# A change to a kernel

A Trainium2 kernel in raw Bass for eight cores. Each change is traced through the code before it is run; then its result is given, and at the end why.

## The inputs

From the reference program:

~~~python
kernel_name = 'mk_seq_preln_d1_jaxref_1024_9df861'
~~~

The reference program's inputs, by name, type and shape, before any split over the cores:

~~~text
L0_attn_x: float32 [4, 4096, 1024]
L0_attn_W_qkv: float32 [3072, 1024]
L0_attn_conv_w: float32 [3072, 1, 4]
L0_attn_W_z: float32 [1024, 1024]
L0_attn_W_b: float32 [16, 1024]
L0_attn_W_a: float32 [16, 1024]
L0_attn_dt_bias: float32 [16]
L0_attn_A_log: float32 [16]
L0_attn_W_out: float32 [1024, 1024]
L0_ffn_G1_R: float32 [1, 32, 4, 32]
L0_ffn_G2_R: float32 [4, 16, 1, 16]
L0_ffn_G1_I: float32 [1, 32, 4, 32]
L0_ffn_G2_I: float32 [4, 16, 1, 16]
L0_ffn_bias_real: float32 [512]
L0_ffn_bias_imag: float32 [512]
~~~

## The kernel

This version passes the check below. Parts that the changes do not touch are left out, as marked.

~~~python
import numpy as np
import contextlib
import concourse.bass as bass
import concourse.mybir as mybir
F32 = mybir.dt.float32
BF16 = mybir.dt.bfloat16
AF = mybir.ActivationFunctionType
ALU = mybir.AluOpType
H, HD, D, CDIM = 16, 64, 1024, 3072
TT = 512
SPLIT = 5
MASKNEG = -57344.0
NW, NB, NK, NR = 6, 6, 3, 4
# ... lines 14 to 70 left out
        sel=sel, mask32=mask32, sufm=sufm,
        bones=bones, bonesq=bones * 0.004096,
        bones32=bones32.reshape(128, 256),
        i128=np.eye(128, dtype=np.float32),
        stc=stc, mvc=mvc.reshape(73, 1024),
        biasri=np.concatenate([br, bi]).reshape(1, 1024),
        g1=g1cols(f("L0_ffn_G1_R"), f("L0_ffn_G1_I")),
        g2=g2rows(f("L0_ffn_G2_R"), f("L0_ffn_G2_I")),
        gsel=np.tile(np.eye(8, dtype=np.float32), (8, 1)),
    )
    common = {k: np.ascontiguousarray(v, dtype=np.float32) for k, v in common.items()}
    in_maps = []
    for core in range(8):
        b, half = core // 2, core % 2
        m = dict(common)
        m["x"] = np.ascontiguousarray(x[b])
        m["half"] = np.array([[half]], np.int32)
        in_maps.append(m)
    return in_maps
K_, V_, Q_, Z_ = 8, 16, 0, 24
class Plan:
    def __init__(self, npre, nown):
        self.npre, self.nown = npre, nown
        self.nt = npre + nown
        self.uses = []
        for u in range(self.nt):
            self.uses += [(u, K_ + i) for i in range(8)]
            for i in range(8):
                self.uses += [(u, V_ + i), (u, Q_ + i), (u, Z_ + i)] if self.own(u) else [(u, V_ + i)]
        self.duses = [k for k in self.uses if k[1] < 24]
        self.wpos = {k: i for i, k in enumerate(self.uses)}
        self.dpos = {k: i for i, k in enumerate(self.duses)}
        self.wfirst, self.wload, self.wkept, self.wscr = [], [], [], {}
        n32, n16, nst = [0] * NW, [0] * NW, [0] * NW
        for i, (u, cc) in enumerate(self.uses):
            sl = i % NW
            self.wkept.append(16 * nst[sl])
            first = cc not in self.wscr
            self.wfirst.append(first)
            if first:
                n32[sl] += 1
                nst[sl] += 1
                self.wscr[cc] = (f"wkeep{sl}", 16 * nst[sl])
                self.wload.append((f"wload32_{sl}", 16 * n32[sl]))
            else:
                n16[sl] += 1
                self.wload.append((f"wload{sl}", 16 * n16[sl]))
        self.kept_all = [(f"wkeep{sl}", 16 * nst[sl]) for sl in range(NW)]
        self.diags = []
        for u, cc in self.duses:
            if cc not in self.diags:
                self.diags.append(cc)
        self.evac, self.kept_halo = {}, {}
        nv = na = 0
        for i, (u, cc) in enumerate(self.duses):
            self.kept_halo[(u, cc)] = i // 2 + 1
            if i % 2 == 1:
                na += 1
                self.evac[(u, cc)] = ("a_pre", na)
            else:
                nv += 1
                self.evac[(u, cc)] = ("v_pre", nv)
        self.bank = {}
    def own(self, u):
        return self.npre <= u < self.nt
    def o(self, u):
        return u - self.npre
    def own_halo(self, u, cc):
        return u == self.npre > 0 and cc < 8
    def projected(self, u):
        return len([k for k in self.uses if k[0] <= u])
    def silu(self, u, cc):
        return self.dpos[(u, cc)] + 1
    def xhome(self, m):
        return m % 4 if m // 4 <= self.npre else m % 2
    def lnhome(self, m):
        return m % 4 if 1 <= m // 4 <= self.npre else m % 2
    def xprev(self, m):
        return [i for i in range(m) if self.xhome(i) == self.xhome(m)]
    def xnext(self, m):
        return next((i for i in range(m + 1, 4 * self.nt) if self.xhome(i) == self.xhome(m)), 4 * self.nt)
    def lnprev(self, m):
        return [i for i in range(m) if self.lnhome(i) == self.lnhome(m)]
    def xsem(self, m):
        return (f"x{self.xhome(m)}", 16 * len(self.xprev(m)) + 16)
    def turned(self, m):
        if m < 4:
            return ("a_first", m + 1)
        return (f"xturn{self.lnhome(m)}", 16 * len([i for i in self.lnprev(m) if i >= 4]) + 16)
    def rstd1(self, m):
        t = m // 4
        if t == 0:
            return 2 * m + 2
        if t <= self.npre:
            return 8 + 2 * t
        return 8 + 2 * self.npre + 4 * (t - self.npre - 1) + 2 * (m % 4 // 2 + 1)
def build_program():
    nc = bass.Bass("TRN2", target_bir_lowering=False)
    es = contextlib.ExitStack()
    def din(name, shape):
        return nc.dram_tensor(name, list(shape), F32, kind="ExternalInput").ap()
    def dint(name, shape, dt):
        return nc.dram_tensor(name, list(shape), dt, kind="Internal").ap()
    d_x = din("x", [8 * TT, D])
    d_half = nc.dram_tensor("half", [1, 1], mybir.dt.int32, kind="ExternalInput").ap()
    d_w = din("wcat", [32, 128, 1024])
    d_wout = din("woutd", [128, 8192])
    d_wab = din("wab", [128, 256])
    d_cw = din("cw", [128, 96])
    d_prow = din("prow", [128, 2])
    d_sel = din("sel", [128, 128])
    d_mask32 = din("mask32", [128, 32])
    d_sufm = din("sufm", [128, 128])
    d_bones = din("bones", [128, 128])
    d_bonesq = din("bonesq", [128, 128])
    d_bones32 = din("bones32", [128, 256])
    d_i128 = din("i128", [128, 128])
    d_stc = din("stc", [73, 512])
    d_mvc = din("mvc", [73, 1024])
    d_bias = din("biasri", [1, 1024])
    d_g1 = din("g1", [64, 256])
    d_g2 = din("g2", [64, 256])
    d_gsel = din("gsel", [64, 8])
    y = nc.dram_tensor("y", [SPLIT * TT, D], F32, kind="ExternalOutput").ap()
    wscr = dint("wscr", [32, 128, 1024], BF16)
    ascr = dint("ascr", [SPLIT, 2, 4, 32, 3, 128], BF16)
    escr = dint("escr", [SPLIT, 16, 4, 128], BF16)
    sb = lambda name, shape, dt=BF16: es.enter_context(nc.sbuf_tensor(name, shape, dt))[:]
    wout = sb("s_wout", [128, 8, 1024])
    wbig = sb("s_wbig", [128, 8, 1024])
    wr = [sb(f"s_w{i}", [128, 1024]) for i in range(NW)]
    dg = sb("s_diag", [128, 24, 512])
    lnxT = [sb(f"s_lnxT{i}", [128, 8, TT]) for i in range(2)]
    pre = sb("s_pre", [128, NB, 516])
# ... lines 205 to 211 stand in the diff
    kt = [sb(f"s_kt{i}", [128, 4, 128]) for i in range(NR)]
    ksq = [sb(f"s_ksq{i}", [128, TT]) for i in range(NK)]
    eb = sb("s_eb", [128, 8, TT])
    og = sb("s_og", [128, 8, TT])
    dsb = [sb(f"s_dsb{i}", [128, 1024]) for i in range(2)]
    osq = [sb(f"s_osq{i}", [128, TT]) for i in range(2)]
    qsq = sb("s_qsq", [128, 2, TT])
    rr = sb("s_rr", [128, 1024], F32)
    st = [sb(f"s_st{i}", [73, TT]) for i in range(2)]
    mv = [sb(f"s_mv{i}", [73, 1024]) for i in range(2)]
    S_f = sb("s_S", [128, 8, 64], F32)
    S_0 = sb("s_S0", [128, 8, 64])
    Sx = [sb(f"s_Sx{i}", [128, 3, 64], F32) for i in range(2)]
    Sb = [sb(f"s_Sb{i}", [128, 3, 64]) for i in range(2)]
    xa = [sb(f"s_xa{i}", [128, D], F32) for i in range(2)]
    x2 = [sb(f"s_x2{i}", [128, D], F32) for i in range(4)]
    lnx = [sb(f"s_lnx{i}", [128, D]) for i in range(2)]
    ln2 = [sb(f"s_ln2{i}", [128, D]) for i in range(2)]
    ln2T = [sb(f"s_ln2T{i}", [128, 8, 128]) for i in range(2)]
    gx = sb("s_gx", [128, 256], F32)
    gA = sb("s_gA", [128, 256], F32)
    gEK = gx[:, 0:128]
    gEA = sb("s_gEA", [128, 128])
    a3 = [sb(f"s_a3{i}", [128, 3, 128]) for i in range(2)]
    tmpA = sb("s_tmpA", [128, 128], F32)
    ekT = [sb(f"s_ekT{i}", [128, 64], F32) for i in range(2)]
    gam = [sb(f"s_gam{i}", [128, 32], F32) for i in range(2)]
    gcol = sb("s_gcol", [128, 1], F32)
    rhs32 = sb("s_rhs32", [128, 32], F32)
    bnA = sb("s_bnA", [128, 4, 16], F32)
    bnB = sb("s_bnB", [128, 4, 16], F32)
    wab = sb("s_wab", [128, 8, 32])
    cw = sb("s_cw", [128, 24, 4], F32)
    prow = sb("s_prow", [128, 4], F32)
    sel = sb("s_sel", [128, 128], F32)
    sufm = sb("s_sufm", [128, 128], F32)
    gsuf = sb("s_gsuf", [128, 1], F32)
    mask32 = sb("s_mask32", [128, 32], F32)
    bones = sb("s_bones", [128, 128])
    bonesq = sb("s_bonesq", [128, 128])
    bones32 = sb("s_bones32", [128, 8, 32])
    i128f = sb("s_i128f", [128, 128], F32)
    i128b = sb("s_i128b", [128, 128])
    biasb = sb("s_biasb", [128, 1024])
    cst = sb("s_cst", [128, 4], F32)
    fg1, fg2, fsel = rr[0:64, 0:256], rr[0:64, 512:768], rr[0:64, 768:776]
    fl = [x2[2 + i][0:64, :].rearrange("p (e d g) -> p e d g", e=8, d=8) for i in range(2)]
    pRG = es.enter_context(nc.psum_tensor("pRG", [128, 2048], F32))[:]
    pR = [pRG[:, 512 * i:512 * i + 512] for i in range(4)]
    pG = es.enter_context(nc.psum_tensor("pG", [128, 512], F32))[:]
    pA = es.enter_context(nc.psum_tensor("pA", [128, 1024], F32))[:]
    pO = es.enter_context(nc.psum_tensor("pO", [128, 512], F32))[:]
    sems = {}
    def sem(name):
        if name not in sems:
            sems[name] = es.enter_context(nc.semaphore(name))
        return sems[name]
    EPS5, ONE, EPS6, EPS11 = (cst[:, i:i + 1] for i in range(4))
    def xrow(m):
        return d_x[m * 128:(m + 1) * 128, :]
    xhomes = [xa[0], xa[1], x2[0], x2[1]]
    lnhomes = [lnx[0], lnx[1], ln2[0], ln2[1]]
    def chunk(c):
        return slice(c * 128, (c + 1) * 128)
    def w_both(j):
        return (wbig[:, 0:4, :].rearrange("p r (f n) -> p (r f) n", f=2)[:, :, 64 * j:64 * j + 64]
                .rearrange("p q (e b) -> p q e b", e=2))
    def u_both(src):
        return src.rearrange("p (e q b) -> p q e b", e=2, q=8)
    def w_low(j, f):
        return (wbig[:, 4:8, 512 * f + 64 * j:512 * f + 64 * j + 64]
                .rearrange("p r (e b) -> p r e b", e=2))
    def u_one(src, f):
        return src.rearrange("p (e r f b) -> p f r e b", e=2, r=4, f=2)[:, f]
    def kind(cc):
        return 0 if K_ <= cc < V_ else 1 if cc >= V_ else 2
    def tensor_program(p):
        pe = nc.tensor
        NPRE, NOWN, NT = p.npre, p.nown, p.nt
        ring_at = [0]
        ring_free = [None] * 4
        a_free = [None]
        def ring(key, name, val):
            k = ring_at[0] % 4
            ring_at[0] += 1
            p.bank[key] = k
# ... lines 298 to 300 left out
            return pR[k]
# ... lines 302 to 305 left out
        def first_turn(m):
            pe.wait_ge(sem("v_norm"), m + 1)
# ... lines 308 to 332 left out
        def conv(u, cc):
# ... lines 334 to 340 left out
            ps = ring(("conv", u, cc), "a_silu", i + 1)
# ... lines 342 to 390 left out
        def qk(u, i):
# ... lines 392 to 394 left out
            for c in range(4):
                for par in range(2):
                    rows = slice(par * 64, par * 64 + 64)
                    ins = pe.matmul(pA[:, par * 512 + c * 128:par * 512 + (c + 1) * 128],
                                    kp[rows, i, chunk(c)], qp[rows, k % NR, chunk(c)],
# ... lines 400 to 407 left out
        def state(u, i):
            a, k = 8 * u + i, 8 * p.o(u) + i
            pe.wait_ge(sem(f"vturn{a % NR}"), 16 * (a // NR + 1))
# ... lines 411 to 415 left out
            for c in range(4):
                col = c if p.own(u) else i
                for par in range(2):
                    ins = pe.matmul(pO[par * 64:par * 64 + 64, col * 64:(col + 1) * 64],
                                    kt[a % NR][:, c, par * 64:par * 64 + 64],
                                    vt[a % NR][:, c, par * 64:par * 64 + 64],
                                    start=(c == 0), stop=(c == 3), tile_position=(0, par * 64))
            ins.then_inc(sem("pe_state"), 1)
        def attend(u, i):
# ... lines 425 to 430 left out
            for c in range(4):
                for par in range(2):
                    pe.matmul(pO[par * 64:par * 64 + 64, chunk(c)],
                              vt[a % NR][:, c, par * 64:par * 64 + 64],
# ... lines 435 to 495 left out
        for u in range(NT):
# ... lines 497 to 504 left out
            conv(u, K_)
# ... lines 506 to 509 left out
            conv(u, K_ + 1)
# ... lines 511 to 515 left out
            conv(u, K_ + 2)
# ... lines 517 to 526 left out
            conv(u, K_ + 3)
# ... lines 528 to 537 left out
            conv(u, K_ + 4)
# ... lines 539 to 544 left out
            conv(u, K_ + 5)
# ... lines 546 to 549 left out
            conv(u, K_ + 6)
# ... lines 551 to 553 left out
            conv(u, K_ + 7)
            ksum(u, 5)
            if not p.own(u):
# ... lines 557 to 565 left out
                conv(u, V_)
# ... lines 567 to 569 left out
                conv(u, V_ + 1)
                gates_turn(u)
                for i in range(3, 8):
# ... lines 573 to 575 left out
                    conv(u, V_ + i - 1)
                    if i > 3:
                        state(u, i - 4)
                conv(u, V_ + 7)
                continue
            for k in range(4):
# ... lines 582 to 593 left out
                conv(u, V_ + a)
# ... lines 595 to 602 left out
                conv(u, Q_ + a)
# ... lines 604 to 617 left out
                conv(u, V_ + b)
# ... lines 619 to 627 left out
                conv(u, Q_ + b)
                if k == 0 and late is not None:
                    outproj(late, 3)
                if k >= 2 and late is not None:
                    ffn(late, 2 * k - 3)
                if k > 0:
                    attend(u, b - 2)
        u = NT - 1
        sums(u, 2)
        decay(u, 6)
        decay(u, 7)
        parts = [(c, hf, out_bank(u, c, hf)) for c in range(2) for hf in range(2)]
        for c, hf, ps in parts:
            out_part(u, c, hf, ps, 0, 4)
        qk(u, 6)
        state(u, 6)
        qk(u, 7)
        attend(u, 6)
        for c, hf, ps in parts:
            out_part(u, c, hf, ps, 4, 6)
        state(u, 7)
        attend(u, 7)
        sums(u, 3)
        for c, hf, ps in parts:
            out_part(u, c, hf, ps, 6, 8)
        outproj(u, 2)
        ffn(u, 0)
        outproj(u, 3)
        ffn(u, 1)
        ffn(u, 2)
        ffn(u, 3)
    def scalar_program(p):
        act = nc.scalar
        NPRE, NOWN, NT = p.npre, p.nown, p.nt
        def rstd(bn, done, val):
            act.activation(out=bn[:, :, 14:15], in_=bn[:, :, 13:14], func=AF.Ln,
                           bias=EPS5).then_inc(sem(done), 1)
            act.wait_ge(sem(done), val + 1)
            act.activation(out=bn[:, :, 15:16], in_=bn[:, :, 14:15], func=AF.Exp,
                           scale=-0.5).then_inc(sem(done), 1)
        def ln1_rstd(m):
            if m >= 4 * NT:
                return
            n = 1 if m < 4 else 4 if m // 4 <= NPRE else 2
            act.wait_ge(sem("v_stat"), 2 * (m + n))
            rstd(bnA[:, m % 4:m % 4 + n, :], "a_rstd", p.rstd1(m) - 2)
        def ln2_rstd(u, c):
            n = 4 * p.o(u) + c
            act.wait_ge(sem("v_stat2"), 2 * n + 4)
            rstd(bnB[:, c:c + 2, :], "a_rstd2", n)
        def ln2_rstd1(u, c):
            n = 4 * p.o(u) + c
            act.wait_ge(sem("v_stat2"), 2 * n + 2)
            rstd(bnB[:, c:c + 1, :], "a_rstd2", 4 * p.o(u) + 2 * c)
        def first_copy(m):
            act.wait_ge(sem("pe_first"), m + 1)
            act.copy(out=lnxT[0][:, :, chunk(m)],
                     in_=pR[p.bank[("first", m)]].bitcast(BF16).rearrange("p (a b) -> p a b", a=8)
                     ).then_inc(sem("a_first"), 1)
        def pre_copy(u, cc):
            i = p.dpos[(u, cc)]
            if i % 2 == 0:
                return
            act.wait_ge(sem("pe_proj"), p.wpos[(u, cc)] + 1)
            if i >= NB:
                act.wait_ge(sem("pe_conv"), i - NB + 1)
                act.wait_ge(sem("v_keephalo"), (i - NB) // 2 + 1)
            act.copy(out=pre[:, i % NB, 3:515], in_=pR[p.bank[(u, cc)]]).then_inc(sem("a_pre"), 1)
        def silu_k(u, j):
            i, k = p.dpos[(u, K_ + j)], 8 * u + j
            act.wait_ge(sem("pe_conv"), i + 1)
            if u > 0:
                act.wait_ge(sem(f"kturn{(k - 8) % NR}"), 16 * ((k - 8) // NR + 1))
                if p.own(u - 1):
                    act.wait_ge(sem("pe_qk"), 8 * p.o(u - 1) + j + 1)
                act.wait_ge(sem("a_ksq"), k - 7)
            act.activation(out=kp[:, j, :], in_=pR[p.bank[("conv", u, K_ + j)]],
                           func=AF.Silu).then_inc(sem("a_silu"), 1)
            act.wait_ge(sem("a_silu"), i + 1)
            if k >= NK:
                act.wait_ge(sem("pe_ksum"), k - NK + 1)
            act.activation(out=ksq[k % NK], in_=kp[:, j, :], func=AF.Square).then_inc(sem("a_ksq"), 1)
# ... lines 710 to 718 stand in the diff
            act.wait_ge(sem("pe_conv"), i + 1)
            if k >= NR:
                act.wait_ge(sem("pe_qk"), k - NR + 1)
                act.wait_ge(sem("v_qt"), (k - NR) // 2 + 1)
                act.wait_ge(sem("a_qsq"), (k - NR) // 2 + 1)
            act.activation(out=qp[:, k % NR, :], in_=pR[p.bank[("conv", u, Q_ + j)]],
                           func=AF.Silu).then_inc(sem("a_silu"), 1)
        def silu_z(u, j):
            k = 8 * p.o(u) + j
            act.wait_ge(sem("pe_proj"), p.wpos[(u, Z_ + j)] + 1)
            if k >= NR:
                act.wait_ge(sem("v_og"), k - NR + 1)
            act.activation(out=zp[k % NR], in_=pR[p.bank[(u, Z_ + j)]],
                           func=AF.Silu).then_inc(sem("a_z"), 1)
        def unfold(j):
            act.wait_ge(sem("pe_unfold"), j + 1)
            src = pR[p.bank[("unfold", j)]]
            act.copy(out=w_both(j), in_=u_both(src))
            act.copy(out=w_low(j, 1), in_=u_one(src, 0))
            act.activation(out=w_low(j, 0), in_=u_one(src, 1), func=AF.Copy,
                           scale=-1.0).then_inc(sem("a_unfold"), 1)
        def gates_ab(u):
            act.wait_ge(sem("pe_gab"), u + 1)
            if u == 0:
                act.wait_ge(sem("c_prow"), 16)
            else:
                act.wait_ge(sem("pe_gturn"), u)
            act.activation(out=gx[:, 0:128], in_=pG[:, 0:128], func=AF.Exp, bias=prow[:, 0:1])
            act.activation(out=gx[:, 128:256], in_=pG[:, 128:256], func=AF.Exp,
                           scale=-1.0).then_inc(sem("a_gab"), 1)
            act.wait_ge(sem("a_gab"), u + 1)
            act.activation(out=gx, in_=gx, func=AF.Ln, bias=ONE).then_inc(sem("a_gln"), 1)
        def gates_last(u):
            act.wait_ge(sem("v_cum"), u + 1)
            if u > 0:
                act.wait_ge(sem("v_rhs"), u)
            if not p.own(u):
                act.wait_ge(sem("pe_suffix"), u + 1)
                if u > 0:
                    act.wait_ge(sem("a_ek"), u)
                act.copy(out=gsuf, in_=pG[:, 32:33]).then_inc(sem("a_suffix"), 1)
                act.wait_ge(sem("a_suffix"), u + 1)
            act.activation(out=gcol, in_=gA[:, 127:128] if p.own(u) else gsuf,
                           func=AF.Exp).then_inc(sem("a_gcol"), 1)
            if p.own(u):
                if p.o(u) > 0:
                    for c in range(4):
                        act.wait_ge(sem(f"ekeep{c}"), 16 * p.o(u))
                act.activation(out=gEA, in_=gA[:, 0:128], func=AF.Exp).then_inc(sem("a_ea"), 1)
        def gates_k(u):
            act.wait_ge(sem("pe_ksum"), 8 * u + 8)
            act.wait_ge(sem("v_cum"), u + 1)
            act.activation(out=gx[:, 0:128], in_=pG[:, 256:384], func=AF.Ln,
                           bias=EPS6).then_inc(sem("a_gk"), 1)
            act.wait_ge(sem("v_at"), u + 1)
            act.activation(out=gEK, in_=gA[:, 128:256], func=AF.Exp, scale=-1.0,
                           bias=gA[:, 127:128] if p.own(u) else gsuf).then_inc(sem("a_ek"), 1)
        def decay(u, i):
            k = 8 * p.o(u) + i
            act.wait_ge(sem("pe_decay"), k + 1)
            if k >= 2:
                act.wait_ge(sem("pe_attend"), k - 1)
            act.activation(out=dsb[k % 2].rearrange("p (r c t) -> p c r t", r=2, c=4),
                           in_=pA.rearrange("p (c r t) -> p c r t", c=4, r=2),
                           func=AF.Exp).then_inc(sem("a_dexp"), 1)
        def square(u, i):
            k = 8 * p.o(u) + i
            act.wait_ge(sem("pe_attend"), k + 1)
            if k >= 2:
                act.wait_ge(sem("pe_ss"), k // 2)
            act.activation(out=osq[k % 2], in_=pO, func=AF.Square).then_inc(sem("a_osq"), 1)
        def q_squares(u, k):
            g = 4 * p.o(u) + k
            s = 2 * g % NR
            act.wait_ge(sem("a_silu"), p.silu(u, Q_ + 2 * k + 1))
            if g > 0:
                act.wait_ge(sem("pe_ss"), g)
            act.activation(out=qsq, in_=qp[:, s:s + 2, :], func=AF.Square).then_inc(sem("a_qsq"), 1)
        def norms(u, k):
            g = 4 * p.o(u) + k
# ... lines 799 to 818 left out
        for u in range(NT):
# ... lines 820 to 905 left out
        u = NT - 1
# ... lines 907 to 915 left out
    def vector_program(p):
        dve = nc.vector
        NPRE, NOWN, NT = p.npre, p.nown, p.nt
        built = [0]
        def ln1_stats(m):
            if m >= 4 * NT:
                return
            bn = bnA[:, m % 4, :]
            dve.wait_ge(sem(p.xsem(m)[0]), p.xsem(m)[1])
            if m >= 4:
                dve.wait_ge(sem("v_norm"), m - 3)
            dve.bn_stats(out=bn[:, 0:6], in_=xhomes[p.xhome(m)][:, 0:512])
            dve.bn_stats(out=bn[:, 6:12], in_=xhomes[p.xhome(m)][:, 512:1024]).then_inc(sem("v_stat"), 1)
            dve.wait_ge(sem("v_stat"), 2 * m + 1)
            dve.bn_aggr(out=bn[:, 12:14], in_=bn[:, 0:12]).then_inc(sem("v_stat"), 1)
        def ln1_norm(m):
            if m >= 4 * NT:
# ... lines 933 to 938 left out
            dve.tensor_scalar(out=lnhomes[p.lnhome(m)], in0=xhomes[p.xhome(m)], scalar1=bn[:, 12:13],
                              scalar2=bn[:, 15:16], op0=ALU.subtract,
                              op1=ALU.mult).then_inc(sem("v_norm"), 1)
# ... lines 942 to 984 left out
        def pre_copy(u, cc):
# ... lines 986 to 990 left out
            dve.tensor_copy(out=pre[:, i % NB, 3:515],
                            in_=pR[p.bank[(u, cc)]]).then_inc(sem("v_pre"), 1)
        def own_halo(u, cc):
# ... lines 994 to 996 left out
            dve.tensor_copy(out=pre[:, p.dpos[(u, cc)] % NB, 0:3],
                            in_=pR[p.bank[("halo", cc)]][:, 1:4]).then_inc(sem("v_ownhalo"), 1)
# ... lines 999 to 1007 left out
        def unfold(j):
            dve.wait_ge(sem("pe_unfold"), j + 1)
            src = pR[p.bank[("unfold", j)]]
# ... lines 1011 to 1081 left out
        def kscale(u, i):
            a = 8 * u + i
            dve.wait_ge(sem(f"kturn{a % NR}"), 16 * (a // NR + 1))
            dve.wait_ge(sem("v_gam"), u + 1)
            k4 = kt[a % NR].rearrange("p c (r d) -> p c r d", r=2)
# ... lines 1087 to 1089 left out
        def qtil(u, k):
# ... lines 1091 to 1094 left out
            s = 2 * g % NR
# ... lines 1096 to 1138 left out
        def gate_z(u, i):
# ... lines 1140 to 1145 left out
            dve.tensor_tensor(out=og[:, i, :], in0=pO, in1=zp[k % NR],
# ... lines 1147 to 1154 left out
        def add_out(u, c):
# ... lines 1156 to 1160 left out
            for hf in range(2):
                half = x2[c][:, hf * 512:(hf + 1) * 512]
                dve.wait_ge(sem("pe_out"), 2 * n + hf + 1)
                dve.tensor_tensor(out=half, in0=pR[p.bank[("out", u, c, hf)]], in1=half,
# ... lines 1165 to 1188 left out
        def add_ffn(u, c):
            n = 4 * p.o(u) + c
            dve.wait_ge(sem("v_bias"), n + 1)
            for hf in range(2):
# ... lines 1193 to 1195 left out
                dve.tensor_tensor(out=h3, in0=pR[p.bank[("ffn", u, c, hf)]].rearrange(
# ... lines 1197 to 1215 left out
        for u in range(NT):
# ... lines 1217 to 1366 left out
        u = NT - 1
# ... lines 1368 to 1390 left out
        ln2_norm(u, 3, True)
        add_bias(u, 3)
        add_ffn(u, 2)
        add_ffn(u, 3)
    def gpsimd_program(p):
        pool = nc.gpsimd
        NPRE, NOWN, NT = p.npre, p.nown, p.nt
        def const(name, out, in_):
            pool.dma_start(out=out, in_=in_).then_inc(sem(name), 16)
        def w_load(u, cc):
            i = (p.wpos[(u, cc)] if u >= 0 else cc - NW) + NW
            if i >= len(p.uses) or not p.wfirst[i]:
                return
            sl = i % NW
            if i >= NW:
                pool.wait_ge(sem("pe_proj"), i - NW + 1)
            if p.wkept[i]:
                pool.wait_ge(sem(f"wkeep{sl}"), p.wkept[i])
            pool.dma_start(out=wr[sl], in_=d_w[p.uses[i][1]]).then_inc(sem(f"wload32_{sl}"), 16)
        def a_keep(u):
            o = p.o(u)
            pool.wait_ge(sem("v_asplit"), 5 * o + 5)
            pool.dma_start(out=ascr[o, 0].rearrange("c r s t -> (c r) s t"),
                           in_=a3[0]).then_inc(sem("akeep"), 16)
            pool.wait_ge(sem("a_ea"), o + 1)
            for c in range(4):
                pool.dma_start(out=escr[o][:, c, :],
                               in_=gEA[32 * c:32 * c + 16, :]).then_inc(sem(f"ekeep{c}"), 16)
        def eb_load(u, h):
            o = p.o(u)
            for c in range(4):
                pool.wait_ge(sem(f"ekeep{c}"), 16 * (o + 1))
            if o > 0:
                pool.wait_ge(sem("pe_attend"), 8 * o - 4 + 4 * h)
            for par in range(2):
                src = escr[o].rearrange("h c t -> h (c t)")[8 * h + par:8 * h + 8:2, :]
                pool.dma_start(out=eb[par * 64:(par + 1) * 64, 4 * h:4 * h + 4, :],
                               in_=src[None, :, :].broadcast_to([64, 4, TT])
                               ).then_inc(sem(f"eb{par}{h}"), 16)
        def t_keep(u):
            o = p.o(u)
            pool.wait_ge(sem("v_tsplit"), 5 * o + 5)
            pool.dma_start(out=ascr[o, 1].rearrange("c r s t -> (c r) s t"),
                           in_=a3[1]).then_inc(sem("tkeep"), 16)
        def exponents(u, i):
            o, k = p.o(u), 8 * p.o(u) + i
            if k >= 2:
                pool.wait_ge(sem("pe_decay"), k - 1)
            else:
                pool.wait_ge(sem(f"c_st{k}"), 16)
                pool.wait_ge(sem(f"c_mv{k}"), 16)
            pool.wait_ge(sem("akeep"), 16 * (o + 1))
            for par in range(2):
                pool.dma_start(out=mv[k % 2][0:3, par * 512:(par + 1) * 512]
                               .rearrange("s (c t) -> s c t", c=4),
                               in_=ascr[o, 0][:, 2 * i + par].rearrange("c s t -> s c t")
                               ).then_inc(sem(f"mv{k % 2}"), 16)
            pool.wait_ge(sem("tkeep"), 16 * (o + 1))
            pool.dma_start(out=st[k % 2][3:9, :].rearrange("q (c t) -> q c t", c=4),
                           in_=ascr[o, 1][:, 2 * i:2 * i + 2].rearrange("c h s t -> (h s) c t")
                           ).then_inc(sem(f"st{k % 2}"), 16)
        def select(u, i):
            k = 8 * p.o(u) + i
            d3 = dsb[k % 2].rearrange("p (a b) -> p a b", a=8)
            pool.wait_ge(sem("a_dexp"), k + 1)
            pool.affine_select(out=d3, in_=d3, pattern=[[0, 8], [1, 128]], compare_op=ALU.is_ge,
                               fill=zero_reg, base=0, channel_multiplier=-1
                               ).then_inc(sem("g_select"), 1)
        def state_copy(u, i):
            if u == NT - 1:
                return
            k = 8 * p.o(u) + i
            pool.wait_ge(sem("v_chain"), 4 * k + 4)
            pool.wait_ge(sem("pe_attend"), k + 1)
            pool.tensor_copy(out=S_0[:, i, :], in_=S_f[:, i, :]).then_inc(sem("g_s0"), 1)
        def state_first():
            pool.wait_ge(sem("v_tile"), 2 * NPRE)
            pool.tensor_copy(out=S_0, in_=S_f).then_inc(sem("g_s0"), 1)
        def wout_load(u, cc, j):
            pool.wait_ge(sem("pe_proj"), p.wpos[(u, cc)])
# ... lines 1471 to 1476 stand in the diff
        pool.wait_ge(sem("x2"), 16)
        for i in range(1, NW):
            w_load(-1, i)
        const("c_bones", bones, d_bones)
        const("c_bones", bonesq, d_bonesq)
        for u in range(NT):
            late = u - 1 if p.own(u - 1) else None
            w_load(u, K_)
            if u == 1 and NPRE == 0:
                wout_load(u, K_, 0)
            if u == 0:
                for e in range(2):
                    const(f"c_st{e}", st[e], d_stc)
                    const(f"c_mv{e}", mv[e], d_mvc)
            if u == NPRE and NPRE:
                m = 4 * u - 1
                pool.wait_ge(sem(p.turned(m)[0]), p.turned(m)[1])
                pool.tensor_copy(out=lhalo, in_=lnxT[(u - 1) % 2][:, :, 508:512]
                                 ).then_inc(sem("g_lhalo"), 1)
            if late is not None:
                select(late, 6)
                select(late, 7)
            if p.own(u):
                a_keep(u)
            w_load(u, K_ + 1)
            if u == 1 and NPRE == 0:
                wout_load(u, K_ + 1, 1)
            w_load(u, K_ + 2)
            if u == 1 and NPRE == 0:
                wout_load(u, K_ + 2, 2)
            w_load(u, K_ + 3)
            if u == 1 and NPRE == 0:
                wout_load(u, K_ + 3, 3)
            w_load(u, K_ + 4)
            if u == 1 and NPRE == 0:
                wout_load(u, K_ + 4, 4)
            if u == NPRE > 0:
                state_first()
            if p.own(u):
                eb_load(u, 0)
            w_load(u, K_ + 5)
            if u == 1 and NPRE == 0:
                wout_load(u, K_ + 5, 5)
            if late is not None:
                state_copy(late, 6)
            w_load(u, K_ + 6)
            if u == 1 and NPRE == 0:
                wout_load(u, K_ + 6, 6)
            w_load(u, K_ + 7)
            if u == 1 and NPRE == 0:
                wout_load(u, K_ + 7, 7)
            if late is not None:
                state_copy(late, 7)
            if p.own(u):
                eb_load(u, 1)
            if not p.own(u):
                for i in range(8):
# ... lines 1534 to 1539 stand in the diff
                w_load(u, V_ + a)
                if k == 0:
                    t_keep(u)
                if k > 0:
                    select(u, a - 2)
                w_load(u, Q_ + a)
                if k > 0:
                    select(u, b - 2)
                exponents(u, a)
                exponents(u, b)
                w_load(u, Z_ + a)
                w_load(u, V_ + b)
                w_load(u, Q_ + b)
                if k > 0:
                    state_copy(u, a - 2)
                w_load(u, Z_ + b)
                if k > 0:
                    state_copy(u, b - 2)
        u = NT - 1
        select(u, 6)
        select(u, 7)
    def sync_program(p):
        sp = nc.sync
        NPRE, NOWN, NT = p.npre, p.nown, p.nt
        def const(name, out, in_):
            sp.dma_start(out=out, in_=in_).then_inc(sem(name), 16)
        def x_load(m):
            if m >= 4 * NT:
                return
            if p.xprev(m):
                sp.wait_ge(sem("v_norm"), p.xprev(m)[-1] + 1)
            sp.dma_start(out=xhomes[p.xhome(m)], in_=xrow(m)).then_inc(sem(p.xsem(m)[0]), 16)
        def weights(u, cc):
            i = p.wpos[(u, cc)]
            if i + 2 < len(p.uses) and p.wfirst[i + 2]:
                w_keep(i + 2)
            i += NW
            if i >= len(p.uses) or p.wfirst[i]:
                return
            sl, nxt = i % NW, p.uses[i][1]
            sp.wait_ge(sem("pe_proj"), i - NW + 1)
            if p.wkept[i]:
                sp.wait_ge(sem(f"wkeep{sl}"), p.wkept[i])
            sp.wait_ge(sem(p.wscr[nxt][0]), p.wscr[nxt][1])
            sp.dma_start(out=wr[sl], in_=wscr[nxt]).then_inc(sem(f"wload{sl}"), 16)
# ... lines 1585 to 1591 stand in the diff
            sp.wait_ge(sem("v_norm"), m + 1)
            if u >= 2:
                sp.wait_ge(sem("pe_proj"), p.projected(u - 2))
            if NPRE and u == NPRE + 1:
# ... lines 1596 to 1602 stand in the diff
            if a >= NR:
                sp.wait_ge(sem("pe_state"), a - NR + 1)
            sp.dma_start_transpose(out=kt[a % NR], in_=kp[:, i, :]).then_inc(sem(f"kturn{a % NR}"), 16)
        def v_turn(u, i):
            a = 8 * u + i
            sp.wait_ge(sem("a_silu"), p.silu(u, V_ + i))
            if a >= NR:
                k = a - NR - 8 * NPRE
                if k >= 0:
# ... lines 1612 to 1618 stand in the diff
                sp.wait_ge(sem(f"yout{c}"), 16 * o)
            elif c < 2:
                sp.wait_ge(sem("v_norm"), 4 * NPRE + c + 3)
            else:
                sp.wait_ge(sem("pe_unfold"), 8)
            sp.dma_start(out=x2[c], in_=xrow(4 * u + c)).then_inc(sem(f"x2load{c}"), 16)
        def x2_turn(u, c):
            n = 4 * p.o(u) + c
            sp.wait_ge(sem("v_norm2"), n + 1)
            if n >= 2:
                sp.wait_ge(sem("pe_ffn"), 2 * n - 2)
            sp.dma_start_transpose(out=ln2T[n % 2], in_=ln2[n % 2]).then_inc(sem(f"x2turn{n % 2}"), 16)
        def y_store(u, c):
            n = 4 * p.o(u) + c
            sp.wait_ge(sem("v_y"), 2 * n + 2)
            sp.dma_start(out=y[n * 128:(n + 1) * 128, :], in_=x2[c]).then_inc(sem(f"yout{c}"), 16)
        const("c_i128f", i128f, d_i128)
        const("c_cw", cw.rearrange("p a b -> p (a b)"), d_cw)
        const("c_prow", prow[:, 0:2], d_prow)
        const("c_sel", sel, d_sel)
        const("c_mask32", mask32, d_mask32)
        if NPRE:
            const("c_sufm", sufm, d_sufm)
        const("c_g", fg1, d_g1)
        const("c_g", fg2, d_g2)
        const("c_g", fsel, d_gsel)
        w_keep(0)
        w_keep(1)
        for m in range(4):
            x_load(p.xnext(m))
        for u in range(NT):
            late = u - 1 if p.own(u - 1) else None
            m = 4 * (u + 1)
            weights(u, K_)
            if u > 0 and late is None:
                v_turn(u - 1, 7)
            weights(u, K_ + 1)
            for j in range(2, 8):
                weights(u, K_ + j)
                if late is not None and j >= 4:
                    xr_load(late, j - 4)
                if not p.own(u) and j >= 4:
                    k_turn(u, j - 4)
            if not p.own(u):
                for i in range(8):
                    weights(u, V_ + i)
                    if i >= 1:
# ... lines 1666 to 1674 stand in the diff
            for k in range(4):
                a, b = 2 * k, 2 * k + 1
                weights(u, V_ + a)
                weights(u, Q_ + a)
                if k in (1, 2):
                    x_turn(m + 2 * k - 2)
                    x_turn(m + 2 * k - 1)
                    if late is not None:
                        x2_turn(late, 2 * k - 2)
                        if k == 1:
                            x2_turn(late, 1)
                v_turn(u, a)
                weights(u, Z_ + a)
                weights(u, V_ + b)
                if k > 0:
                    k_turn(u, a)
                weights(u, Q_ + b)
                if k > 0:
                    k_turn(u, b)
                v_turn(u, b)
                if k >= 2 and late is not None:
                    if k == 2:
                        x2_turn(late, 3)
                    y_store(late, 2 * k - 4)
                weights(u, Z_ + b)
            if late is not None:
                y_store(late, 1)
                y_store(late, 3)
        u = NT - 1
        for c in range(4):
            xr_load(u, c)
        for c in range(4):
            x2_turn(u, c)
            if c > 0:
                y_store(u, c - 1)
        y_store(u, 3)
        for name, val in p.kept_all:
            if val:
                sp.wait_ge(sem(name), val)
        for c in range(4):
            sp.wait_ge(sem(f"yout{c}"), 16 * NOWN)
    es.enter_context(nc.Block())
    for m in range(4):
        nc.sync.dma_start(out=xhomes[m], in_=xrow(m)).then_inc(sem(f"x{m}"), 16)
    nc.gpsimd.dma_start(out=i128b, in_=d_i128).then_inc(sem("c_i128b"), 16)
    nc.gpsimd.dma_start(out=wab.rearrange("p a b -> p (a b)"), in_=d_wab).then_inc(sem("c_wab"), 16)
    nc.gpsimd.dma_start(out=wr[0], in_=d_w[K_]).then_inc(sem("wload32_0"), 16)
    half = nc.values_load(d_half, min_val=0, max_val=1,
                          skip_runtime_bounds_check_because="the launch gives 0 or 1")
    def programs(p):
        tensor_program(p)
        scalar_program(p)
        vector_program(p)
        gpsimd_program(p)
        sync_program(p)
    with nc.If(half < 1):
        programs(Plan(0, SPLIT))
    with nc.Else():
        programs(Plan(SPLIT, 8 - SPLIT))
    es.close()
    return nc
from concourse.bass_utils import run_bass_kernel_spmd
def kernel(**inputs):
    in_maps = host_prep(inputs)
    nc = build_program()
    res = run_bass_kernel_spmd(nc, in_maps, core_ids=list(range(8)))
    out = np.empty((4, 4096, 1024), np.float32)
    cut = SPLIT * TT
    for core in range(8):
        b, half = core // 2, core % 2
        if half == 0:
            out[b, 0:cut] = res.results[core]["y"]
        else:
            out[b, cut:] = res.results[core]["y"][0:4096 - cut]
    return out
~~~

## The check

Each version is built for the chip and then run in the instruction-level simulator with its race detector on. The run must end, and the outputs must be finite and agree with the reference within bounds. A version can fail by a data race, a semaphore race, a deadlock, NaN or inf, wrong values, a read of memory that it has not written, or a refusal by the build. The simulator fills memory that was never written with NaN and refuses most reads of bytes that still belong to an earlier tile.

## Change 1, to the kernel above

~~~diff
--- before.py
+++ after.py
@@ -205,7 +205,7 @@
     halo = sb("s_halo", [128, 3, 8, 4])
     lhalo = sb("s_lhalo", [128, 8, 4])
     kp = sb("s_k", [128, 8, TT])
-    vp = [sb(f"s_v{i}", [128, TT]) for i in range(2)]
+    vp = [sb(f"s_v{i}", [128, TT]) for i in range(4)]
     qp = sb("s_q", [128, NR, TT])
     zp = [sb(f"s_z{i}", [128, TT]) for i in range(NR)]
     vt = [sb(f"s_vt{i}", [128, 4, 128]) for i in range(NR)]
@@ -710,9 +710,9 @@
         def silu_v(u, j):
             i, a = p.dpos[(u, V_ + j)], 8 * u + j
             act.wait_ge(sem("pe_conv"), i + 1)
-            if a >= 2:
-                act.wait_ge(sem(f"vturn{(a - 2) % NR}"), 16 * ((a - 2) // NR + 1))
-            act.activation(out=vp[a % 2], in_=pR[p.bank[("conv", u, V_ + j)]],
+            if a >= 4:
+                act.wait_ge(sem(f"vturn{a % NR}"), 16 * (a // NR))
+            act.activation(out=vp[a % 4], in_=pR[p.bank[("conv", u, V_ + j)]],
                            func=AF.Silu).then_inc(sem("a_silu"), 1)
         def silu_q(u, j):
             i, k = p.dpos[(u, Q_ + j)], 8 * p.o(u) + j
@@ -1471,6 +1471,11 @@
             const(f"c_wout{j}", wout[:, j, :], d_wout[:, j * 1024:(j + 1) * 1024])
             if j == 7:
                 const("c_bias", biasb, d_bias.broadcast_to([128, 1024]))
+        def x_load(m):
+            if m >= 4 * NT:
+                return
+            pool.wait_ge(sem("v_norm"), p.xprev(m)[-1] + 1)
+            pool.dma_start(out=xhomes[p.xhome(m)], in_=xrow(m)).then_inc(sem(p.xsem(m)[0]), 16)
         const("c_bones32", bones32.rearrange("p a b -> p (a b)"), d_bones32)
         zero_reg = pool.to_reg(0.0)
         pool.wait_ge(sem("v_init"), 1)
@@ -1534,6 +1539,9 @@
                     w_load(u, V_ + i)
                     if u == NPRE - 1:
                         wout_load(u, V_ + i, i)
+                    if i in (2, 4):
+                        x_load(p.xnext(4 * u + 2 + i))
+                        x_load(p.xnext(4 * u + 3 + i))
                 continue
             for k in range(4):
                 a, b = 2 * k, 2 * k + 1
@@ -1585,7 +1593,7 @@
         def w_keep(i):
             sp.wait_ge(sem(p.wload[i][0]), p.wload[i][1])
             sp.dma_start(out=wscr[p.uses[i][1]], in_=wr[i % NW]).then_inc(sem(f"wkeep{i % NW}"), 16)
-        def x_turn(m):
+        def x_turn(m, load=True):
             if m >= 4 * NT:
                 return
             u, c = m // 4, m % 4
@@ -1596,7 +1604,8 @@
                 sp.wait_ge(sem("g_lhalo"), 1)
             sp.dma_start_transpose(out=lnxT[u % 2][:, :, chunk(c)],
                                    in_=lnhomes[p.lnhome(m)]).then_inc(sem(p.turned(m)[0]), 16)
-            x_load(p.xnext(m))
+            if load:
+                x_load(p.xnext(m))
         def k_turn(u, i):
             a = 8 * u + i
             sp.wait_ge(sem("a_silu"), p.silu(u, K_ + i))
@@ -1612,7 +1621,7 @@
                     sp.wait_ge(sem("pe_attend"), k + 1)
                 else:
                     sp.wait_ge(sem("pe_state"), a - NR + 1)
-            sp.dma_start_transpose(out=vt[a % NR], in_=vp[a % 2]).then_inc(sem(f"vturn{a % NR}"), 16)
+            sp.dma_start_transpose(out=vt[a % NR], in_=vp[a % 4]).then_inc(sem(f"vturn{a % NR}"), 16)
         def xr_load(u, c):
             o = p.o(u)
             if o > 0:
@@ -1666,9 +1675,9 @@
                         v_turn(u, i - 1)
                     if i >= 4:
                         k_turn(u, i)
-                    if i in (1, 4):
-                        x_turn(m + (0 if i == 1 else 2))
-                        x_turn(m + (1 if i == 1 else 3))
+                    if i in (1, 3):
+                        x_turn(m + i - 1, False)
+                        x_turn(m + i, False)
                 continue
             k_turn(u, 0)
             k_turn(u, 1)
~~~

### Trace

**Step 1. Hunks.**
- `vp` goes from two to four tiles of [128, 512] BF16.
- `silu_v` writes `vp[a % 4]` and waits on `vturn{a % NR}` from `a >= 4`.
- GPSIMD gains an `x_load` that writes `xhomes` and increments `x{home}` by 16.
- In prefix tiles GPSIMD calls it at `i in (2, 4)`.
- `x_turn` gains `load`, and its `x_load` becomes conditional.
- `v_turn` reads `vp[a % 4]`.
- In prefix tiles `x_turn` moves from `i in (1, 4)` to `(1, 3)` with `False`.

**Step 2. Space.** Bytes per partition, in order:
- wout, wbig, wr, dg, lnxT: 16384+16384+12288+24576+16384 = 86016.
- pre, halo, lhalo, kp: +6192+192+64+8192 = 100656.
- vp 4096, then qp, zp, vt, kt at 4096 each: 121136.
- ksq, eb, og, dsb, osq, qsq: +3072+8192+8192+4096+2048+2048 = 148784.
- rr, st, mv: +4096+2048+4096 = 159024.
- S_f, S_0, Sx, Sb: +2048+1024+1536+768 = 164400.
- xa, x2, lnx, ln2, ln2T: +8192+16384+4096+4096+4096 = 201264.
- gx, gA, gEA, a3, tmpA, ekT, gam, gcol, rhs32: +1024+1024+256+1536+512+512+256+4+128 = 206516.
- bnA, bnB, wab, cw, prow, sel, sufm, gsuf, mask32: +256+256+512+384+16+512+512+4+128 = 209096.
- bones, bonesq, bones32, i128f, i128b, biasb, cst: +256+256+512+512+256+2048+16 = 212952.

The Trainium skill's SBUF page gives 224 KiB active less 16 KiB of descriptor scratch, about 208 KiB, or 212992 bytes. The plain sum leaves 40 bytes. Rounding `pre`, `gcol`, `prow`, `gsuf` and `cst` up to 32 bytes would add 104 and overflow. Nothing printed shows that this allocator rounds, so the total fits as written, with real doubt remaining.

**Step 3. Reuse of `vp`.** Does the new wait cover the right transpose? At a = 4 the wait is `vturn0 >= 16`, the completion of a = 0, which read `vp[0]`. At a = 21 it is `vturn1 >= 80`, and uses 1, 5, 9, 13, 17 give exactly 80. At a = 63 it is `vturn3 >= 240`, and uses 3 to 59 number 15. The next increment on that semaphore, from a itself, is issued only after `sp.wait_ge(sem("a_silu"), p.silu(u, V_ + i))`. The full multiple of 16 therefore belongs to the earlier transpose. Writer and reader both index `a % 4`.

**Step 4. Removed wait on a - 2.** What else could lean on it? `vt[a % NR]` is guarded in `v_turn` by `pe_attend` or `pe_state`. `kp` has its own `kturn` wait in `silu_k`, and the PSUM source is guarded by `pe_conv` and the ring. The wait is loosened, but with these guards nothing printed loses its order.

**Step 5. Coverage of the x loads.** Under `Plan(5, 3)` at u = 0, SP formerly loaded `xnext(4..7)` = 8 to 11. GPSIMD at i = 2 loads `xnext(4)`, `xnext(5)`, and at i = 4 `xnext(6)`, `xnext(7)`: the same set. At u = 2 it loads 16 to 19. At u = 4, `xnext(20)` = 24 and `xnext(21)` = 25, while `xnext(22)` and `xnext(23)` give 32 and return. Own tiles keep the default `load=True`. With `Plan(0, 5)` the prefix branch never runs. No tile is loaded twice or missed.

**Step 6. Overwriting `xhomes`.** Load 8 waits `v_norm >= p.xprev(8)[-1] + 1` = 5. That is the normalisation of tile 4, the last reader of home 0, and its statistics come before it. Load 24 waits 21, for tile 20. Each is fenced by the DVE completion count. The operands are FP32 DRAM to FP32 SBUF, plain copies and legal on GPSIMD.

**Step 7. `x{home}` with two issuers.** Can a wait be met by different increments? On home 0, tiles 0 and 4 are loaded by SP, 8 to 24 by GPSIMD, and 26 by SP again. Before tile 8 is issued, DVE has waited `x0 >= 32` and normalised tile 4, and GPSIMD has seen that through `v_norm`. Tile 26 waits `v_norm >= 25`, so tile 24's 48 + 64 = 112 has landed and been consumed. Only one load per home is ever in flight, which meets the DMA page's warning about shared counts. The kernel elsewhere keeps separate names for the two queues (`wload32_`, `wload`). The Trainium skill does not say that mixing issuers on one semaphore is refused.

**Step 8. GPSIMD blocking.** At u = 0 the first x wait stands after `w_load(0, V_ + 2)`. Its index is 10 + 6 = 16, a second use, so it returns. Position 15, V7, was already issued. Thus no first-use weight of u = 0 is held behind `v_norm >= 5`. For u = 1 to 4 the weights come from SP. At u = 4 `wout_load` for V3 on sits behind `v_norm >= 22`, which belongs to the tile SP turns at i = 1. The consumer `out_part` lines are left out; no printed cycle leads back.

**Step 9. The earlier `x_turn`.** SP now waits at i = 3 for `v_norm` 4u + 7 and 4u + 8, ahead of `v_turn(u, 3)` and `k_turn(u, 4)`. Could those normalisations need either? Before the stop SP has issued `v_turn` 0 to 2, `k_turn` 0 to 3 and weights six uses beyond V3. PE can run states 0 to 2. `state(u, 3)`, needing `v_turn(3)`, comes only in the i = 7 trip. ACT can run through V6, since `silu_v(u, 6)` needs transpose 2. A cycle would need DVE to place these normalisations after `kscale(u, 4)` or after work behind state 3. That order is in left-out lines, so it is neither shown nor excluded.

**Step 10. Target of the turn.** `x_turn` writes `lnxT[u % 2]` only after `pe_proj >= p.projected(u - 2)`, kept unchanged, with `g_lhalo` kept on its branch. Moving the call does not loosen these. All crossbar transposes remain on SP, so there is one transpose stream; the GPSIMD loads are ordinary copies, which need no separation from it.

**Step 11. Weighing.** No printed line gives a race, a lost load or a cycle. The riskiest new access is GPSIMD's write to `xhomes`, closed by `pool.wait_ge(sem("v_norm"), p.xprev(m)[-1] + 1)`. The largest doubt is a build refusal: 40 bytes of slack, or mixed issuers on `x{home}`. After it comes a deadlock at the earlier turn. The forecast is a pass, held with limited confidence.

Verdict before the run: it passes the check (chance of passing: 60 in 100).

### Result

The version was refused by the build.

~~~text
AssertionError: ran out of SBUF while allocating tensor s_biasb (dt.bfloat16[128, 1024]); need 2048B, have 1856B (base=227488, top=229344)
  line 1748, in kernel: nc = build_program()
  line 255, in build_program: biasb = sb("s_biasb", [128, 1024])
  line 198, in <lambda>: sb = lambda name, shape, dt=BF16: es.enter_context(nc.sbuf_tensor(name, shape, dt))[:]
~~~

## Trying a fix

The build refuses `s_biasb`: it needs 2048 bytes per partition, but only 1856 remain between base 227488 and top 229344, a shortage of 192. The address 229344 is 32 below 224 KiB. Taking the 16384 bytes of scratch from the base leaves 211104, against step 2's plain sum of 210888 before `biasb`. Rounding `pre`, `gcol`, `prow` and `gsuf` to 32 bytes explains 88 of the 216; the other 128 are in use unseen. `cst` still follows. The line that sets this off is `vp` with `range(4)`: its two extra tiles add 2048 bytes. A repair has to free at least 224 bytes, counting a rounded `cst`. One `vp` tile is 1024, so three tiles keep a deeper ring without aliasing other data. Writer, reader and the wait on transpose `a - 3` must then agree.

~~~diff
--- before.py
+++ after.py
@@ -206,5 +206,5 @@
     lhalo = sb("s_lhalo", [128, 8, 4])
     kp = sb("s_k", [128, 8, TT])
-    vp = [sb(f"s_v{i}", [128, TT]) for i in range(4)]
+    vp = [sb(f"s_v{i}", [128, TT]) for i in range(3)]
     qp = sb("s_q", [128, NR, TT])
     zp = [sb(f"s_z{i}", [128, TT]) for i in range(NR)]
@@ -711,7 +711,7 @@
             i, a = p.dpos[(u, V_ + j)], 8 * u + j
             act.wait_ge(sem("pe_conv"), i + 1)
-            if a >= 4:
-                act.wait_ge(sem(f"vturn{a % NR}"), 16 * (a // NR))
-            act.activation(out=vp[a % 4], in_=pR[p.bank[("conv", u, V_ + j)]],
+            if a >= 3:
+                act.wait_ge(sem(f"vturn{(a - 3) % NR}"), 16 * ((a - 3) // NR + 1))
+            act.activation(out=vp[a % 3], in_=pR[p.bank[("conv", u, V_ + j)]],
                            func=AF.Silu).then_inc(sem("a_silu"), 1)
         def silu_q(u, j):
@@ -1622,5 +1622,5 @@
                 else:
                     sp.wait_ge(sem("pe_state"), a - NR + 1)
-            sp.dma_start_transpose(out=vt[a % NR], in_=vp[a % 4]).then_inc(sem(f"vturn{a % NR}"), 16)
+            sp.dma_start_transpose(out=vt[a % NR], in_=vp[a % 3]).then_inc(sem(f"vturn{a % NR}"), 16)
         def xr_load(u, c):
             o = p.o(u)
~~~

With three tiles 2880 bytes remain at `biasb`; after its 2048 and 32 for `cst`, 800 are left. At the turn in trip 3, SP has issued V transposes 0 to 2, so ACT reaches V5, as it did at the old stop in trip 4 with two tiles. The fourth state and `k_turn(u, 4)` still come later than before, so a deadlock in left-out order is possible. Mixed issuers on `x{home}` are the other hidden risk. Chance of passing: 66 in 100.

The patched version stopped with an error in the simulator.

~~~text
RuntimeError: Attempt to update semaphore #100 x0 in software dma but it must start at 0 and instead its value is 32
~~~

### A second try, on top of the first

The SBUF refusal is gone, so the first cause held; it hid a second fault, in the x loads. Software DMA meets `x0` at 32, although it must start at 0. Tiles 0 and 4 of home 0 are loaded by SP and leave 16 + 16. The change's Pool `x_load` then issues tile 8 on the same `p.xsem(m)[0]`. Homes 1 to 3 have the same slip. Each home needs a count raised only by Pool for tiles 8 to 25, while SP's own count must skip those tiles for tile 26 on. `c_st0`, `c_st1`, `c_mv0` and `c_mv1` are Pool-only, stand at 16 after one constant and need no new semaphores. A Pool wait for the previous count orders each new increment after the counted ones. Changing `xsem` serves the DVE wait and both issuers.

~~~diff
--- before.py
+++ after.py
@@ -153,5 +153,12 @@
         return [i for i in range(m) if self.lnhome(i) == self.lnhome(m)]
     def xsem(self, m):
-        return (f"x{self.xhome(m)}", 16 * len(self.xprev(m)) + 16)
+        pooled = self.xpool(m)
+        n = len([i for i in self.xprev(m) if self.xpool(i) == pooled])
+        if pooled:
+            return (("c_st0", "c_st1", "c_mv0", "c_mv1")[self.xhome(m)], 16 * n + 32)
+        return (f"x{self.xhome(m)}", 16 * n + 16)
+    def xpool(self, m):
+        prev = self.xprev(m)
+        return bool(prev) and 4 <= prev[-1] < 4 * self.npre + 4
     def turned(self, m):
         if m < 4:
@@ -1476,4 +1483,5 @@
                 return
             pool.wait_ge(sem("v_norm"), p.xprev(m)[-1] + 1)
+            pool.wait_ge(sem(p.xsem(m)[0]), p.xsem(m)[1] - 16)
             pool.dma_start(out=xhomes[p.xhome(m)], in_=xrow(m)).then_inc(sem(p.xsem(m)[0]), 16)
         const("c_bones32", bones32.rearrange("p a b -> p (a b)"), d_bones32)
~~~

Tile 8 now waits for `c_st0` at 16 and raises it to 32; tile 24 ends it at 96. Tile 26 takes `x0` to 48. With `Plan(0, 5)`, `xpool` is always false and the counts stay as before. `exponents` still passes at 16. Left-out waits on these constants or on `x{home}` could disagree, and the earlier turn may still deadlock. Neither is visible in printed lines, so a pass is somewhat more likely than not. Chance of passing: 69 in 100.

The patched version passed the check.

The pass confirms both repairs in the simulator: three `vp` tiles fit, and the Pool x loads run on counts of their own. It was not run on a chip. The patch cures the fault. It gives up the fourth `vp` tile. "Each home needs a count" is too strong: two homes loaded together could share one, if each wait on it is for the count that both loads together reach. The early `x_turn` passed only together with the rest.

## Why change 1 failed

Two rules decide. The allocator's limit, taken from the first message: a tensor has to fit below the top, and the start at 16512 and the rounding to 32 bytes are likely, inferred from the base. Before the change two `vp` tiles left 1824 bytes. The second, from the simulator's message and the Trainium skill's DMA page: a semaphore must be 0 at its first software DMA. Before, SP alone issued the x loads.

On a chip. The build refuses this version, so no program exists and nothing reaches a chip.

The trace in hindsight. Step 2 failed. Its tensor sum, 212952, is right, and so is the 104 bytes of rounding. It then took the skill page's "≈208 KiB" as an exact 212992 and closed on "Nothing printed shows that this allocator rounds". The page marks that figure approximate. Against 40 bytes of apparent slack, five tensors whose sizes are not multiples of 32 should have tipped the forecast to a refusal by the build: rounding alone overflows by 64. By the message the room after the inferred start is 212832 and the padded need 213056, an overflow of 224 in all.

Step 7 failed too. It asked whether a wait could be met by the wrong increments and left out the value at which GPSIMD first meets the semaphore. The DMA page asks for 0 at the first DMA use, and the separate `wload32_` and `wload` names that step 7 noticed were the hint. Its total of 112 for tile 24 is right, but it is 32 from SP (tiles 0 and 4) and 80 from GPSIMD (tiles 8 to 24), not 48 + 64.

Step 11 named both doubts, the slack and the mixed issuers, yet ranked a pass above them. Both were real.

The early `x_turn` that step 9 left open stands unchanged in the patched version, which completed in the simulator with three `vp` tiles, not four.

To carry over. When a change enlarges an SBUF buffer in a nearly full kernel, add up every tensor with each size rounded up to a multiple of 32 bytes, and treat a total within a few hundred bytes of an approximate limit as a likely refusal. When it moves a DMA to GPSIMD, check that its semaphore is still 0 at the first software DMA.
